# A change to a kernel

A Trainium2 kernel in raw Bass. Each change is traced through the code before it is run; then its result is given, and at the end why.

## The inputs

From the reference program:

~~~python
kernel_name = 'mk_seq_preln_d1_jaxref_r8_5d7cf7'
~~~

The reference program's inputs, by name, type and shape:

~~~text
L0_attn_hidden_states: float32 [32, 256, 128]
L0_attn_Wq: float32 [128, 128]
L0_attn_Wk: float32 [128, 128]
L0_attn_Wv: float32 [128, 128]
L0_attn_Wg: float32 [128, 128]
L0_attn_Wo: float32 [128, 128]
L0_attn_lepe_w: float32 [128, 1, 5]
L0_attn_lepe_b: float32 [128]
L0_ffn_kernel: bfloat16 [128, 128]
L0_ffn_input_scale: float32 [1]
L0_ffn_kernel_scale: float32 [1]
L0_ffn_bias: bfloat16 [128]
~~~

## The kernel

This version passes the check below. Parts that the changes do not touch are left out, as marked.

~~~python
from collections import namedtuple
from contextlib import ExitStack
import concourse.bass as bass
from concourse import mybir
P = 128
D = 128
B, S = 32, 256
H, DK = 8, 16
HALF = DK // 2
TAPS = 5
EPS = 1e-5
ROPE_BASE = 10000.0
TPB = S // P
BPU = 2
TPU = TPB * BPU
U = B // BPU
W = TPU * P
DEN = H
NW = D + DEN
LAG = 4
UNROLL = 4
F32 = mybir.dt.float32
# ... lines 23 to 25 left out
ALU = mybir.AluOpType
ACT = mybir.ActivationFunctionType
Unit = namedtuple("Unit", "n r")
def unit(step, back):
    return Unit(step.n - back, (step.r - back) % UNROLL)
def live(u):
    return not isinstance(u.n, int) or 0 <= u.n < U
def begun(u, back):
    return not isinstance(u.n, int) or u.n >= back
def count(u, back=0):
    n = u.n - back
    return min(n, U - 1) + 1 if isinstance(n, int) else n + 1
def run_steps(eng, step):
    for t in range(UNROLL):
        step(Unit(t, t % UNROLL))
    with eng.Fori(UNROLL, U, UNROLL) as i:
        for k in range(UNROLL):
            step(Unit(i + k, k))
    for t in range(U, U + LAG):
        step(Unit(t, t % UNROLL))
def build(nc, x, wq, wk, wv, wg, wo, lepe_w, lepe_b, ffn_w, s_in, s_k, ffn_b,
          cos_c, sin_c, ident_c, mask_c, hmask_c, sel_c, vrow_c, out):
    ctx = ExitStack()
    with ctx:
        def sb(name, shape, dt=F32):
            return ctx.enter_context(nc.sbuf_tensor(name, shape, dt))
        def ps(name, shape):
            return ctx.enter_context(nc.psum_tensor(name, shape, F32))
        def sem(name):
            return ctx.enter_context(nc.semaphore(name))
# ... lines 56 to 68 left out
        conv_w = sb("conv_w", [P, TAPS])
# ... lines 70 to 79 left out
        qr = sb("qr", [P, W])
        qn = sb("qn", [P, W])
        minus_half = sb("minus_half", [P, TPU])
        minus_one = sb("minus_one", [P, TPU])
        eps = sb("eps", [P, TPU])
        xs = sb("xs", [P, UNROLL, TPU, D])
        st1 = sb("st1", [P, 2, TPU, 6])
        mv1 = sb("mv1", [P, 2, TPU, 2])
        nm1 = sb("nm1", [P, 2, TPU])
        ve1 = sb("ve1", [P, 2, TPU])
        rs1 = sb("rs1", [P, 2, TPU])
        nmr1 = sb("nmr1", [P, 2, TPU])
        h = sb("h", [P, 2, TPU, D])
        hT = sb("hT", [P, 2, W])
        rc = sb("rc", [P, BPU, TPB, 2, D])
        rs = sb("rs", [P, BPU, TPB, 2, D])
        qk = sb("qk", [P, 2, BPU, 2, TPB * 2, D // 2])
        gv = sb("gv", [P, UNROLL, TPU, 2 * D + 1])
        qT = sb("qT", [P, 2, W])
        vT = sb("vT", [P, 2, BPU, S])
# ... lines 100 to 102 left out
        vrow = sb("vrow", [3 * BPU, 2, NW], BF16)
        kvs = sb("kvs", [P, 2, BPU, NW])
        acc = sb("acc", [P, 2, BPU, S])
        rden = sb("rden", [P, TPU, H])
        t1 = sb("t1", [P, TPU, D])
        t2 = sb("t2", [P, 2, TPU, D])
        o = sb("o", [P, 2, TPU, D])
        oT = sb("oT", [P, 2, W])
        x2 = sb("x2", [P, 2, TPU, D])
        st2 = sb("st2", [P, 2, TPU, 6])
        mv2 = sb("mv2", [P, 2, TPU, 2])
        nm2 = sb("nm2", [P, 2, TPU])
        ve2 = sb("ve2", [P, 2, TPU])
        rs2 = sb("rs2", [P, 2, TPU])
        nmr2 = sb("nmr2", [P, 2, TPU])
# ... lines 118 to 136 left out
        x_in = [sem(f"x_in{r}") for r in range(UNROLL)]
# ... lines 138 to 144 left out
        const_set = sem("const_set")
        stats1_done = sem("stats1_done")
        aggr1_done = sem("aggr1_done")
        nm1_done = sem("nm1_done")
        pow1_done = sem("pow1_done")
        rstd1_done = sem("rstd1_done")
        h_done = sem("h_done")
        hT_filled = sem("hT_filled")
        hT_done = sem("hT_done")
# ... lines 154 to 156 left out
        rope_done = [sem(f"rope_done{j}") for j in range(BPU)]
        qk_done = [sem(f"qk_done{j}") for j in range(BPU)]
        vT_filled = sem("vT_filled")
        vT_done = sem("vT_done")
        tap0_done = sem("tap0_done")
        conv_done = [sem(f"conv_done{j}") for j in range(TAPS - 1)]
        vsp1 = sem("vsp1")
        vsp2 = sem("vsp2")
        vsp_done = sem("vsp_done")
        vrow_filled = sem("vrow_filled")
        vrow_done = sem("vrow_done")
        qT_filled = sem("qT_filled")
        qT_done = sem("qT_done")
        kv_filled = sem("kv_filled")
        kvs_done = sem("kvs_done")
        num_filled = sem("num_filled")
# ... lines 173 to 177 left out
        oT_filled = sem("oT_filled")
        oT_done = sem("oT_done")
        proj_filled = sem("proj_filled")
        x2_done = sem("x2_done")
        stats2_done = sem("stats2_done")
        aggr2_done = sem("aggr2_done")
        nm2_done = sem("nm2_done")
        pow2_done = sem("pow2_done")
        rstd2_done = sem("rstd2_done")
        h2_done = sem("h2_done")
        h2T_filled = sem("h2T_filled")
        q8_done = sem("q8_done")
        y_filled = sem("y_filled")
        yb_done = sem("yb_done")
        yc_done = sem("yc_done")
        ob_done = sem("ob_done")
# ... lines 194 to 197 left out
        def _(sp):
            def load_x(u):
                if begun(u, UNROLL):
                    sp.wait_ge(x2_done, count(u, UNROLL))
                sp.dma_start(xs[:, u.r], x_v[u.n]).then_inc(x_in[u.r], 16)
            def store(u):
                if not live(u):
                    return
                sp.wait_ge(ob_done, count(u))
                sp.dma_start(out_v[u.n], ob[:, u.r % 2]).then_inc(ob_free[u.r % 2], 16)
            load_x(Unit(0, 0))
            def step(t):
                if live(unit(t, 4)):
                    store(unit(t, 4))
                if live(unit(t, -1)):
                    load_x(unit(t, -1))
            for t in range(UNROLL):
                step(Unit(t, t))
            with sp.Fori(UNROLL, U - UNROLL, UNROLL) as i:
                for k in range(UNROLL):
                    step(Unit(i + k, k))
            for t in range(U - UNROLL, U + LAG):
                step(Unit(t, t % UNROLL))
            for r in range(2):
                sp.wait_ge(ob_free[r], 16 + 16 * (U // 2))
        @block.scalar
        def _(act):
# ... lines 225 to 232 left out
            for dst, src in loads:
                act.dma_start(dst, src).then_inc(c_in, 16)
            assert len(loads) == N_LOADS
            act.wait_ge(c_in, 16 * N_LOADS)
            def quantise(u):
                act.wait_ge(h2T_filled, count(u))
                if begun(u, 1):
                    act.wait_ge(y_filled, count(u, 1))
                act.nop(nofuse=True)
                nc.scalar.activation(q8[:, u.r % 2], p_h2T, ACT.Copy, scale=rsc[:, 0:1],
                                     saturate=False).then_inc(q8_done, 1)
            def norm1(u):
                if not live(u):
                    return
                s = u.r % 2
                act.wait_ge(rstd1_done, count(u))
                if begun(u, 2):
                    act.wait_ge(hT_filled, count(u, 2))
                for t in range(TPU):
                    last = nc.scalar.activation(h[:, s, t], xs[:, u.r, t], ACT.Identity, scale=rs1[:, s, t:t + 1],
                                                bias=nmr1[:, s, t:t + 1])
                last.then_inc(h_done, 1)
            def norm2(u):
                if not live(u):
                    return
                s = u.r % 2
                act.wait_ge(rstd2_done, count(u))
                if begun(u, 1):
                    act.wait_ge(h2T_filled, count(u, 1))
                for t in range(TPU):
                    last = nc.scalar.activation(h2[:, s, t], x2[:, s, t], ACT.Identity, scale=rs2[:, s, t:t + 1],
                                                bias=nmr2[:, s, t:t + 1])
                last.then_inc(h2_done, 1)
            def quantise_if_small(u):
                if not live(u):
                    return
                with act.If(is_small == 1):
                    quantise(u)
            def move_vT(u):
                if not live(u):
                    return
                act.wait_ge(vT_filled, count(u))
                if begun(u, 2):
                    act.wait_ge(vsp_done, count(u, 2))
                if begun(u, 2):
                    act.wait_ge(conv_done[-1], count(u, 2))
                for j in range(BPU):
                    last = nc.scalar.activation(vT[:, u.r % 2, j], p_vT[:, j], ACT.Copy,
                                                accum_out=vsum[:, u.r % 2, j:j + 1])
                last.then_inc(vT_done, 1)
                if begun(u, 2):
                    act.wait_ge(lepe_filled, count(u, 2))
                nc.scalar.activation(acc[:, u.r % 2], p_vT, ACT.Identity, scale=conv_w[:, TAPS // 2:TAPS // 2 + 1],
                                     bias=conv_b[:, 0:1]).then_inc(tap0_done, 1)
            def move_y(u):
                if not live(u):
                    return
                act.wait_ge(y_filled, count(u))
                if begun(u, 1):
                    act.wait_ge(yc_done, count(u, 1))
                nc.scalar.activation(yb[:, u.r % 2], p_y[:].rearrange("p (t d) -> p t d", t=TPU), ACT.Copy,
                                     scale=ysc[:, 0:1]).then_inc(yb_done, 1)
            def move_qT(u):
                if not live(u):
                    return
                act.wait_ge(qT_filled, count(u))
                if begun(u, 2):
                    act.wait_ge(num_filled, count(u, 2))
                nc.scalar.activation(qT[:, u.r % 2], p_qT[:], ACT.Copy).then_inc(qT_done, 1)
            def move_vrow(u):
                if not live(u):
                    return
                act.wait_ge(vrow_filled, count(u))
                nc.scalar.activation(vrow[:, u.r % 2, 0:D], p_vrow, ACT.Copy).then_inc(vrow_done, 1)
            def move_oT(u):
                if not live(u):
                    return
                act.wait_ge(oT_filled, count(u))
                if begun(u, 1):
                    act.wait_ge(proj_filled, count(u, 1))
                nc.scalar.activation(oT[:, u.r % 2], p_oT, ACT.Copy).then_inc(oT_done, 1)
            def move_hT(u):
                if not live(u):
                    return
                act.wait_ge(hT_filled, count(u))
                if begun(u, 2):
                    act.wait_ge(gv_filled[-1], count(u, 2))
                nc.scalar.activation(hT[:, u.r % 2], p_hT, ACT.Copy).then_inc(hT_done, 1)
            def move_gv(u, j):
                if not live(u):
                    return
                act.wait_ge(gv_filled[j], count(u))
                if begun(u, 3):
                    act.wait_ge(o_done, count(u, 3))
                nc.scalar.activation(gv[:, u.r, TPB * j:TPB * (j + 1), 0:2 * D], p_gv[j][:],
                                     ACT.Copy).then_inc(gv_done[j], 1)
            def step(t):
                move_hT(unit(t, 1))
                move_oT(unit(t, 3))
                move_vT(unit(t, 2))
                move_qT(unit(t, 2))
                move_vrow(unit(t, 2))
                norm2(unit(t, 3))
                move_gv(unit(t, 1), 0)
                quantise_if_small(unit(t, 3))
                move_gv(unit(t, 1), 1)
                move_y(unit(t, 3))
                norm1(unit(t, 0))
            act.wait_ge(w_ready, 1)
            is_small = act.value_load(small[0:1, 0:1], min_val=0, max_val=1)
            run_steps(act, step)
        @block.gpsimd
        def _(pool):
            nc.gpsimd.memset(minus_half[:], -0.5)
            nc.gpsimd.memset(minus_one[:], -1.0)
            nc.gpsimd.memset(eps[:], EPS)
            for r in range(2):
                nc.gpsimd.memset(ob[:, r, 0, 0:1], 0.0).then_inc(ob_free[r], 16)
            nc.gpsimd.memset(gv[:, :, :, 2 * D:2 * D + 1], 1.0).then_inc(const_set, 1)
            pool.wait_ge(const_set, 1)
            def add_rope(u):
                if not live(u):
                    return
                for j in range(BPU):
                    pool.wait_ge(rope_done[j], count(u))
                    if begun(u, 2):
                        pool.wait_ge(kv_filled, count(u, 2))
                    nc.gpsimd.tensor_tensor(
                        qk[:, u.r % 2, j].rearrange("p q t d -> p t q d"),
                        rc[:, j].rearrange("p a h (q d) -> p (a h) q d", q=2),
                        rs[:, j].rearrange("p a h (q d) -> p (a h) q d", q=2), ALU.add).then_inc(qk_done[j], 1)
            def gate(u):
                if not live(u):
                    return
                pool.wait_ge(t2_done, count(u))
                if begun(u, 1):
                    pool.wait_ge(oT_filled, count(u, 1))
                nc.gpsimd.tensor_tensor(o[:, u.r % 2], t2[:, u.r % 2], gv[:, u.r, :, 0:D],
                                        ALU.mult).then_inc(o_done, 1)
            def split_vsum(u):
                if not live(u):
                    return
                s = u.r % 2
                pool.wait_ge(vT_done, count(u))
                if begun(u, 2):
                    pool.wait_ge(vrow_filled, count(u, 2))
                pool.nop(nofuse=True)
                nc.gpsimd.tensor_scalar(vsp[:, s, :, 0], vsum[:, s], 1.0, 0.0, ALU.mult,
                                        ALU.add).then_inc(vsp1, 1)
                pool.wait_ge(vsp1, count(u))
                nc.gpsimd.tensor_tensor(vres[:, s], vsum[:, s], vsp[:, s, :, 0], ALU.subtract)
                nc.gpsimd.tensor_tensor(vsp[:, s, :, 1], vsum[:, s], vsp[:, s, :, 0],
                                        ALU.subtract).then_inc(vsp2, 1)
                pool.wait_ge(vsp2, count(u))
                nc.gpsimd.tensor_tensor(vsp[:, s, :, 2], vres[:, s], vsp[:, s, :, 1],
                                        ALU.subtract).then_inc(vsp_done, 1)
            def rstd(u, mv, nm, ve, rst, nmr, aggr_done, nm_done, pow_done, rstd_done):
                s = u.r % 2
                pool.wait_ge(aggr_done, count(u))
                nc.gpsimd.tensor_tensor(nm[:, s], mv[:, s, :, 0], minus_one[:], ALU.mult)
                nc.gpsimd.tensor_tensor(ve[:, s], mv[:, s, :, 1], eps[:], ALU.add).then_inc(nm_done, 1)
                pool.wait_ge(nm_done, count(u))
                nc.gpsimd.tensor_tensor(rst[:, s], ve[:, s], minus_half[:], ALU.pow).then_inc(pow_done, 1)
                pool.wait_ge(pow_done, count(u))
                nc.gpsimd.tensor_tensor(nmr[:, s], nm[:, s], rst[:, s], ALU.mult).then_inc(rstd_done, 1)
            def rstd1(u):
                if not live(u):
                    return
                if begun(u, 2):
                    pool.wait_ge(h_done, count(u, 2))
                rstd(u, mv1, nm1, ve1, rs1, nmr1, aggr1_done, nm1_done, pow1_done, rstd1_done)
            def rstd2(u):
                if not live(u):
                    return
                if begun(u, 1):
                    pool.wait_ge(h2_done, count(u, 1))
                rstd(u, mv2, nm2, ve2, rs2, nmr2, aggr2_done, nm2_done, pow2_done, rstd2_done)
            def final_sum(u):
                if not live(u):
                    return
                s = u.r % 2
                pool.wait_ge(yc_done, count(u))
                pool.wait_ge(ob_free[s], (u.n - s) * 8 + 16)
                nc.gpsimd.tensor_tensor(ob[:, s], x2[:, s], yc[:, s], ALU.add).then_inc(ob_done, 1)
            def step(t):
                gate(unit(t, 3))
                add_rope(unit(t, 2))
                split_vsum(unit(t, 2))
                rstd2(unit(t, 3))
                final_sum(unit(t, 4))
                rstd1(unit(t, 0))
            run_steps(pool, step)
        @block.vector
        def _(dve):
# ... lines 427 to 462 left out
            def quantise_if_wide(u):
                if not live(u):
                    return
                def link_nth(n, ins):
                    ins.then_inc(rounding[n], 1)
                    dve.wait_ge(rounding[n], count(u))
                    dve.nop(nofuse=True)
                with dve.If(is_small == 0):
                    dve.wait_ge(h2T_filled, count(u))
                    if begun(u, 1):
                        dve.wait_ge(y_filled, count(u, 1))
                    dve.nop(nofuse=True)
                    link_nth(8, nc.vector.tensor_scalar(qv[:], p_h2T, rsc[:, 0:1], None, ALU.mult))
                    round_e4m3fn(q16[:], W, link_nth)
                    nc.vector.tensor_copy(qe[:, 0:1], rsc[:, 0:1]).then_inc(q8_done, 1)
            def rope(u, j):
                if not live(u):
                    return
                dve.wait_ge(qk_filled[j], count(u))
                if begun(u, 1):
                    dve.wait_ge(qk_done[j], count(u, 1))
                nc.vector.tensor_tensor(rc[:, j], p_qk[j][:], cos_t[:].rearrange("p a (h d) -> p a h d", h=2),
                                        ALU.mult)
                nc.vector.tensor_tensor(rs[:, j], p_qk[j][:, :, ::-1, :],
                                        sin_t[:].rearrange("p a (h d) -> p a h d", h=2),
                                        ALU.mult).then_inc(rope_done[j], 1)
# ... lines 489 to 498 left out
            def add_lepe(u):
                if not live(u):
                    return
                dve.wait_ge(lepe_filled, count(u))
                dve.wait_ge(t1_done, count(u))
                if begun(u, 2):
                    dve.wait_ge(o_done, count(u, 2))
                nc.vector.tensor_tensor(t2[:, u.r % 2], t1[:], p_lepe[:], ALU.add).then_inc(t2_done, 1)
            def stats(u, src, st, mv, stats_done, aggr_done):
                for t in range(TPU):
                    last = nc.vector.bn_stats(st[:, u.r % 2, t], src[:, t])
                last.then_inc(stats_done, 1)
                dve.wait_ge(stats_done, count(u))
                dve.nop(nofuse=True)
                for t in range(TPU):
                    last = nc.vector.bn_aggr(mv[:, u.r % 2, t], st[:, u.r % 2, t])
                last.then_inc(aggr_done, 1)
            def stats1(u):
                if not live(u):
                    return
                dve.wait_ge(x_in[u.r], (u.n - u.r) * (16 // UNROLL) + 16)
                if begun(u, 2):
                    dve.wait_ge(h_done, count(u, 2))
                stats(u, xs[:, u.r], st1, mv1, stats1_done, aggr1_done)
            def conv(u, first, end):
                if not live(u):
                    return
                s = u.r % 2
                if first == 0:
                    dve.wait_ge(vT_done, count(u))
                    dve.wait_ge(tap0_done, count(u))
                for n in range(first, end):
                    k = (0, 1, 3, 4)[n]
                    off = k - TAPS // 2
                    lo, hi = max(0, -off), min(S, S - off)
                    if n:
                        dve.wait_ge(conv_done[n - 1], count(u))
                    part = acc[:, s, :, lo:hi]
                    nc.vector.scalar_tensor_tensor(out=part, in0=vT[:, s, :, lo + off:hi + off],
                                                   scalar=conv_w[:, k:k + 1], in1=part, op0=ALU.mult,
                                                   op1=ALU.add).then_inc(conv_done[n], 1)
            def mask_kv(u):
                if not live(u):
                    return
                s = u.r % 2
                dve.wait_ge(kv_filled, count(u))
                if begun(u, 2):
                    dve.wait_ge(num_filled, count(u, 2))
                nc.vector.tensor_tensor(kvs[:, s, :, 0:D], p_kv[:, :, 0:D],
                                        mask[:].unsqueeze(1).to_broadcast([P, BPU, D]), ALU.mult)
                nc.vector.tensor_tensor(kvs[:, s, :, D:NW], p_kv[:, :, D:D + 1].to_broadcast([P, BPU, H]),
                                        hmask[:].unsqueeze(1).to_broadcast([P, BPU, H]),
                                        ALU.mult).then_inc(kvs_done, 1)
            def residual(u):
                if not live(u):
                    return
                s = u.r % 2
                dve.wait_ge(proj_filled, count(u))
                if begun(u, 2):
                    dve.wait_ge(ob_done, count(u, 2))
                nc.vector.tensor_tensor(x2[:, s], xs[:, u.r], p_proj, ALU.add).then_inc(x2_done, 1)
                dve.wait_ge(x2_done, count(u))
                stats(u, x2[:, s], st2, mv2, stats2_done, aggr2_done)
            def add_bias(u):
                if not live(u):
                    return
                s = u.r % 2
                dve.wait_ge(yb_done, count(u))
                nc.vector.tensor_tensor(yc[:, s], yb[:, s], fb[:].unsqueeze(1).to_broadcast([P, TPU, D]),
                                        ALU.add).then_inc(yc_done, 1)
            def step(t):
                rope(unit(t, 2), 0)
                add_bias(unit(t, 4))
                rope(unit(t, 2), 1)
                residual(unit(t, 3))
                conv(unit(t, 2), 0, 2)
                mask_kv(unit(t, 2))
                conv(unit(t, 2), 2, 4)
                divide(unit(t, 2))
                stats1(unit(t, 0))
                quantise_if_wide(unit(t, 3))
                add_lepe(unit(t, 2))
            setup()
            nc.vector.tensor_copy(qe[:, 0:1], ysc[:]).then_inc(w_ready, 1)
# ... lines 583 to 586 left out
        def _(pe):
# ... lines 588 to 597 left out
            def attend(u):
                if not live(u):
                    return
                s = u.r % 2
                pe.wait_ge(qT_done, count(u))
                pe.wait_ge(kvs_done, count(u))
                pe.wait_ge(vrow_done, count(u))
                if begun(u, 1):
                    pe.wait_ge(x2_done, count(u, 1))
                for t in range(TPU):
                    j = t // TPB
                    nc.tensor.matmul(p_num[:, t, 0:NW], qT[:, s, t * P:(t + 1) * P], kvs[:, s, j],
                                     start=True, stop=False)
                    last = nc.tensor.matmul(p_num[:, t, 0:NW], sel[:, j], vrow[:, s], start=False, stop=True)
                last.then_inc(num_filled, 1)
            def transpose_lepe(u):
                if not live(u):
                    return
                s = u.r % 2
                pe.wait_ge(conv_done[-1], count(u))
                if begun(u, 1):
                    pe.wait_ge(oT_done, count(u, 1))
                for t in range(TPU):
                    a = t % TPB
                    last = nc.tensor.transpose(p_lepe[:, t], acc[:, s, t // TPB, a * P:(a + 1) * P], ident[:])
                last.then_inc(lepe_filled, 1)
            def transpose_v(u):
                if not live(u):
                    return
                pe.wait_ge(gv_done[0], count(u))
                pe.wait_ge(gv_done[1], count(u))
                for t in range(TPU):
                    a = t % TPB
                    last = nc.tensor.transpose(p_vT[:, t // TPB, a * P:(a + 1) * P], gv[:, u.r, t, D:2 * D], ident[:])
                last.then_inc(vT_filled, 1)
            def transpose_h(u):
                if not live(u):
                    return
                s = u.r % 2
                pe.wait_ge(h_done, count(u))
                if begun(u, 1):
                    pe.wait_ge(gv_done[1], count(u, 1))
                for t in range(TPU):
                    last = nc.tensor.transpose(p_hT[:, t * P:(t + 1) * P], h[:, s, t], ident[:])
                last.then_inc(hT_filled, 1)
            def transpose_q(u):
# ... lines 644 to 649 left out
                for t in range(TPU):
                    last = nc.tensor.transpose(p_qT[:, t * P:(t + 1) * P], qk_tile(u, 0, t), ident[:])
                last.then_inc(qT_filled, 1)
            def key_value(u):
                if not live(u):
                    return
                if begun(u, 1):
                    pe.wait_ge(t1_done, count(u, 1))
                for t in range(TPU):
                    last = nc.tensor.matmul(p_kv[:, t // TPB, 0:D + 1], qk_tile(u, 1, t), gv[:, u.r, t, D:2 * D + 1],
                                            start=(t % TPB == 0), stop=(t % TPB == TPB - 1))
                last.then_inc(kv_filled, 1)
            def transpose_h2(u):
                if not live(u):
                    return
                s = u.r % 2
                pe.wait_ge(h2_done, count(u))
                pe.wait_ge(qT_done, count(u, -1))
                for t in range(TPU):
                    last = nc.tensor.transpose(p_h2T[:, t * P:(t + 1) * P], h2[:, s, t], identb[:])
                last.then_inc(h2T_filled, 1)
            def vsum_rows(u):
                if not live(u):
                    return
                s = u.r % 2
                pe.wait_ge(vsp_done, count(u))
                pe.wait_ge(rope_done[0], count(u))
                nc.tensor.matmul(p_vrow, vsp[:, s].rearrange("p j c -> p (j c)"), identb[:], start=True,
                                 stop=True).then_inc(vrow_filled, 1)
            def project_h(u, j):
                if not live(u):
                    return
                s = u.r % 2
                pe.wait_ge(hT_done, count(u))
                if begun(u, 1):
                    pe.wait_ge(rope_done[j], count(u, 1))
                if j == 0 and begun(u, 1):
                    pe.wait_ge(tap0_done, count(u, 1))
                    pe.wait_ge(vrow_done, count(u, 1))
                for a in range(TPB):
                    t = TPB * j + a
                    last_qk = nc.tensor.matmul(p_qk[j][:, a].rearrange("p h d -> p (h d)"),
                                               hT[:, s, t * P:(t + 1) * P],
                                               w_qk[:].rearrange("p a q d -> p (a q d)"), start=True, stop=True)
                    last_gv = nc.tensor.matmul(p_gv[j][:, a], hT[:, s, t * P:(t + 1) * P],
                                               w_gv[:].rearrange("p g d -> p (g d)"), start=True, stop=True)
                last_qk.then_inc(qk_filled[j], 1)
                last_gv.then_inc(gv_filled[j], 1)
# ... lines 698 to 705 left out
            def ffn(u):
                if not live(u):
                    return
                s = u.r % 2
                pe.wait_ge(q8_done, count(u))
                pe.nop(nofuse=True)
                def products(q):
                    for t in range(TPU):
                        last = nc.tensor.matmul(p_y[:, t * P:(t + 1) * P], q[:, t * P:(t + 1) * P], fwq[:],
                                                start=True, stop=True)
                    last.then_inc(y_filled, 1)
                with pe.If(is_small == 1):
                    products(q8[:, s])
                with pe.If(is_small == 0):
                    products(q16)
            def project_o(u):
                if not live(u):
                    return
                s = u.r % 2
                pe.wait_ge(oT_done, count(u))
                pe.wait_ge(t1_done, count(u))
                for t in range(TPU):
                    last = nc.tensor.matmul(p_proj[:, t], oT[:, s, t * P:(t + 1) * P], w_o[:], start=True, stop=True)
                last.then_inc(proj_filled, 1)
            def step(t):
                transpose_h(unit(t, 1))
                transpose_o(unit(t, 3))
                project_o(unit(t, 3))
                transpose_v(unit(t, 2))
                transpose_q(unit(t, 2))
                key_value(unit(t, 2))
                vsum_rows(unit(t, 2))
                project_h(unit(t, 1), 0)
                attend(unit(t, 2))
                transpose_h2(unit(t, 3))
                transpose_lepe(unit(t, 2))
                project_h(unit(t, 1), 1)
                ffn(unit(t, 3))
            run_steps(pe, step)
N_LOADS = 18
N_ROUNDING = 9
SMALL = 21.0
_INS = ["L0_attn_hidden_states", "L0_attn_Wq", "L0_attn_Wk", "L0_attn_Wv", "L0_attn_Wg", "L0_attn_Wo",
        "L0_attn_lepe_w", "L0_attn_lepe_b", "L0_ffn_kernel", "L0_ffn_input_scale", "L0_ffn_kernel_scale",
# ... lines 750 to 762 left out
    scale = f32(DK) ** f32(-0.5)
# ... lines 764 to 770 left out
def kernel(**inputs):
# ... lines 772 to 778 left out
    for name, a in named:
        arrays[f"in_{name}_dram"] = a
        args.append(nc.dram_tensor(f"in_{name}_dram", a.shape, _mybir.dt.from_np(a.dtype), kind="ExternalInput").ap())
    args.append(nc.dram_tensor("out_dram", (B, S, D), F32, kind="ExternalOutput").ap())
# ... lines 783 to 786 left out
~~~

## The check

Each version is built for the chip and then run in the instruction-level simulator with its race detector on. The run must end, and the outputs must be finite and agree with the reference within bounds. A version can fail by a data race, a semaphore race, a deadlock, NaN or inf, wrong values, a read of memory that it has not written, or a refusal by the build. The simulator fills memory that was never written with NaN and refuses most reads of bytes that still belong to an earlier tile.

## Change 1, to the kernel above

~~~diff
--- before.py
+++ after.py
@@ -30,6 +30,9 @@
     return Unit(step.n - back, (step.r - back) % UNROLL)
 def live(u):
     return not isinstance(u.n, int) or 0 <= u.n < U
+def reach(k):
+    off = k - TAPS // 2
+    return max(0, -off), min(S, S - off)
 def begun(u, back):
     return not isinstance(u.n, int) or u.n >= back
 def count(u, back=0):
@@ -80,12 +83,9 @@
         qr = sb("qr", [P, W])
         qn = sb("qn", [P, W])
         minus_half = sb("minus_half", [P, TPU])
-        minus_one = sb("minus_one", [P, TPU])
-        eps = sb("eps", [P, TPU])
         xs = sb("xs", [P, UNROLL, TPU, D])
         st1 = sb("st1", [P, 2, TPU, 6])
         mv1 = sb("mv1", [P, 2, TPU, 2])
-        nm1 = sb("nm1", [P, 2, TPU])
         ve1 = sb("ve1", [P, 2, TPU])
         rs1 = sb("rs1", [P, 2, TPU])
         nmr1 = sb("nmr1", [P, 2, TPU])
@@ -103,6 +103,7 @@
         vrow = sb("vrow", [3 * BPU, 2, NW], BF16)
         kvs = sb("kvs", [P, 2, BPU, NW])
         acc = sb("acc", [P, 2, BPU, S])
+        outer = sb("outer", [P, 2, len(OUTER), BPU, S])
         rden = sb("rden", [P, TPU, H])
         t1 = sb("t1", [P, TPU, D])
         t2 = sb("t2", [P, 2, TPU, D])
@@ -111,7 +112,6 @@
         x2 = sb("x2", [P, 2, TPU, D])
         st2 = sb("st2", [P, 2, TPU, 6])
         mv2 = sb("mv2", [P, 2, TPU, 2])
-        nm2 = sb("nm2", [P, 2, TPU])
         ve2 = sb("ve2", [P, 2, TPU])
         rs2 = sb("rs2", [P, 2, TPU])
         nmr2 = sb("nmr2", [P, 2, TPU])
@@ -145,9 +145,9 @@
         const_set = sem("const_set")
         stats1_done = sem("stats1_done")
         aggr1_done = sem("aggr1_done")
-        nm1_done = sem("nm1_done")
+        ve1_done = sem("ve1_done")
         pow1_done = sem("pow1_done")
-        rstd1_done = sem("rstd1_done")
+        nmr1_done = sem("nmr1_done")
         h_done = sem("h_done")
         hT_filled = sem("hT_filled")
         hT_done = sem("hT_done")
@@ -159,7 +159,9 @@
         vT_filled = sem("vT_filled")
         vT_done = sem("vT_done")
         tap0_done = sem("tap0_done")
-        conv_done = [sem(f"conv_done{j}") for j in range(TAPS - 1)]
+        conv_done = [sem(f"conv_done{n}") for n in range(len(INNER))]
+        outer_done = [sem(f"outer_done{n}") for n in range(len(OUTER))]
+        outer_added = [sem(f"outer_added{n}") for n in range(len(OUTER))]
         vsp1 = sem("vsp1")
         vsp2 = sem("vsp2")
         vsp_done = sem("vsp_done")
@@ -181,9 +183,9 @@
         x2_done = sem("x2_done")
         stats2_done = sem("stats2_done")
         aggr2_done = sem("aggr2_done")
-        nm2_done = sem("nm2_done")
+        ve2_done = sem("ve2_done")
         pow2_done = sem("pow2_done")
-        rstd2_done = sem("rstd2_done")
+        nmr2_done = sem("nmr2_done")
         h2_done = sem("h2_done")
         h2T_filled = sem("h2T_filled")
         q8_done = sem("q8_done")
@@ -236,8 +238,6 @@
             act.wait_ge(c_in, 16 * N_LOADS)
             def quantise(u):
                 act.wait_ge(h2T_filled, count(u))
-                if begun(u, 1):
-                    act.wait_ge(y_filled, count(u, 1))
                 act.nop(nofuse=True)
                 nc.scalar.activation(q8[:, u.r % 2], p_h2T, ACT.Copy, scale=rsc[:, 0:1],
                                      saturate=False).then_inc(q8_done, 1)
@@ -245,7 +245,7 @@
                 if not live(u):
                     return
                 s = u.r % 2
-                act.wait_ge(rstd1_done, count(u))
+                act.wait_ge(nmr1_done, count(u))
                 if begun(u, 2):
                     act.wait_ge(hT_filled, count(u, 2))
                 for t in range(TPU):
@@ -256,9 +256,7 @@
                 if not live(u):
                     return
                 s = u.r % 2
-                act.wait_ge(rstd2_done, count(u))
-                if begun(u, 1):
-                    act.wait_ge(h2T_filled, count(u, 1))
+                act.wait_ge(nmr2_done, count(u))
                 for t in range(TPU):
                     last = nc.scalar.activation(h2[:, s, t], x2[:, s, t], ACT.Identity, scale=rs2[:, s, t:t + 1],
                                                 bias=nmr2[:, s, t:t + 1])
@@ -274,22 +272,34 @@
                 act.wait_ge(vT_filled, count(u))
                 if begun(u, 2):
                     act.wait_ge(vsp_done, count(u, 2))
-                if begun(u, 2):
                     act.wait_ge(conv_done[-1], count(u, 2))
                 for j in range(BPU):
                     last = nc.scalar.activation(vT[:, u.r % 2, j], p_vT[:, j], ACT.Copy,
                                                 accum_out=vsum[:, u.r % 2, j:j + 1])
                 last.then_inc(vT_done, 1)
+            def conv_middle(u):
+                if not live(u):
+                    return
+                act.wait_ge(vT_filled, count(u))
                 if begun(u, 2):
                     act.wait_ge(lepe_filled, count(u, 2))
                 nc.scalar.activation(acc[:, u.r % 2], p_vT, ACT.Identity, scale=conv_w[:, TAPS // 2:TAPS // 2 + 1],
                                      bias=conv_b[:, 0:1]).then_inc(tap0_done, 1)
+            def conv_outer(u, n):
+                if not live(u):
+                    return
+                k = OUTER[n]
+                lo, hi = reach(k)
+                off = k - TAPS // 2
+                act.wait_ge(vT_done, count(u))
+                if begun(u, 2):
+                    act.wait_ge(outer_added[n], count(u, 2))
+                nc.scalar.activation(outer[:, u.r % 2, n, :, lo:hi], vT[:, u.r % 2, :, lo + off:hi + off], ACT.Copy,
+                                     scale=conv_w[:, k:k + 1]).then_inc(outer_done[n], 1)
             def move_y(u):
                 if not live(u):
                     return
                 act.wait_ge(y_filled, count(u))
-                if begun(u, 1):
-                    act.wait_ge(yc_done, count(u, 1))
                 nc.scalar.activation(yb[:, u.r % 2], p_y[:].rearrange("p (t d) -> p t d", t=TPU), ACT.Copy,
                                      scale=ysc[:, 0:1]).then_inc(yb_done, 1)
             def move_qT(u):
@@ -303,6 +313,8 @@
                 if not live(u):
                     return
                 act.wait_ge(vrow_filled, count(u))
+                if begun(u, 2):
+                    act.wait_ge(num_filled, count(u, 2))
                 nc.scalar.activation(vrow[:, u.r % 2, 0:D], p_vrow, ACT.Copy).then_inc(vrow_done, 1)
             def move_oT(u):
                 if not live(u):
@@ -327,46 +339,46 @@
                 nc.scalar.activation(gv[:, u.r, TPB * j:TPB * (j + 1), 0:2 * D], p_gv[j][:],
                                      ACT.Copy).then_inc(gv_done[j], 1)
             def step(t):
-                move_hT(unit(t, 1))
+                conv_middle(unit(t, 2))
+                conv_outer(unit(t, 2), 0)
+                conv_outer(unit(t, 2), 1)
+                norm2(unit(t, 4))
+                quantise_if_small(unit(t, 4))
                 move_oT(unit(t, 3))
-                move_vT(unit(t, 2))
+                move_gv(unit(t, 1), 1)
+                move_y(unit(t, 4))
+                norm1(unit(t, 0))
+                move_gv(unit(t, 1), 0)
+                move_vrow(unit(t, 2))
                 move_qT(unit(t, 2))
-                move_vrow(unit(t, 2))
-                norm2(unit(t, 3))
-                move_gv(unit(t, 1), 0)
-                quantise_if_small(unit(t, 3))
-                move_gv(unit(t, 1), 1)
-                move_y(unit(t, 3))
-                norm1(unit(t, 0))
+                move_hT(unit(t, 0))
+                move_vT(unit(t, 1))
             act.wait_ge(w_ready, 1)
             is_small = act.value_load(small[0:1, 0:1], min_val=0, max_val=1)
             run_steps(act, step)
         @block.gpsimd
         def _(pool):
             nc.gpsimd.memset(minus_half[:], -0.5)
-            nc.gpsimd.memset(minus_one[:], -1.0)
-            nc.gpsimd.memset(eps[:], EPS)
             for r in range(2):
                 nc.gpsimd.memset(ob[:, r, 0, 0:1], 0.0).then_inc(ob_free[r], 16)
             nc.gpsimd.memset(gv[:, :, :, 2 * D:2 * D + 1], 1.0).then_inc(const_set, 1)
             pool.wait_ge(const_set, 1)
-            def add_rope(u):
-                if not live(u):
-                    return
-                for j in range(BPU):
-                    pool.wait_ge(rope_done[j], count(u))
-                    if begun(u, 2):
-                        pool.wait_ge(kv_filled, count(u, 2))
-                    nc.gpsimd.tensor_tensor(
-                        qk[:, u.r % 2, j].rearrange("p q t d -> p t q d"),
-                        rc[:, j].rearrange("p a h (q d) -> p (a h) q d", q=2),
-                        rs[:, j].rearrange("p a h (q d) -> p (a h) q d", q=2), ALU.add).then_inc(qk_done[j], 1)
+            def add_rope(u, j):
+                if not live(u):
+                    return
+                pool.wait_ge(rope_done[j], count(u))
+                if begun(u, 2):
+                    pool.wait_ge(kv_filled, count(u, 2))
+                nc.gpsimd.tensor_tensor(
+                    qk[:, u.r % 2, j].rearrange("p q t d -> p t q d"),
+                    rc[:, j].rearrange("p a h (q d) -> p (a h) q d", q=2),
+                    rs[:, j].rearrange("p a h (q d) -> p (a h) q d", q=2), ALU.add).then_inc(qk_done[j], 1)
             def gate(u):
                 if not live(u):
                     return
                 pool.wait_ge(t2_done, count(u))
-                if begun(u, 1):
-                    pool.wait_ge(oT_filled, count(u, 1))
+                if begun(u, 2):
+                    pool.wait_ge(oT_filled, count(u, 2))
                 nc.gpsimd.tensor_tensor(o[:, u.r % 2], t2[:, u.r % 2], gv[:, u.r, :, 0:D],
                                         ALU.mult).then_inc(o_done, 1)
             def split_vsum(u):
@@ -386,27 +398,34 @@
                 pool.wait_ge(vsp2, count(u))
                 nc.gpsimd.tensor_tensor(vsp[:, s, :, 2], vres[:, s], vsp[:, s, :, 1],
                                         ALU.subtract).then_inc(vsp_done, 1)
-            def rstd(u, mv, nm, ve, rst, nmr, aggr_done, nm_done, pow_done, rstd_done):
-                s = u.r % 2
-                pool.wait_ge(aggr_done, count(u))
-                nc.gpsimd.tensor_tensor(nm[:, s], mv[:, s, :, 0], minus_one[:], ALU.mult)
-                nc.gpsimd.tensor_tensor(ve[:, s], mv[:, s, :, 1], eps[:], ALU.add).then_inc(nm_done, 1)
-                pool.wait_ge(nm_done, count(u))
-                nc.gpsimd.tensor_tensor(rst[:, s], ve[:, s], minus_half[:], ALU.pow).then_inc(pow_done, 1)
-                pool.wait_ge(pow_done, count(u))
-                nc.gpsimd.tensor_tensor(nmr[:, s], nm[:, s], rst[:, s], ALU.mult).then_inc(rstd_done, 1)
-            def rstd1(u):
-                if not live(u):
-                    return
+            def pow1(u):
+                if not live(u):
+                    return
+                s = u.r % 2
+                pool.wait_ge(ve1_done, count(u))
                 if begun(u, 2):
                     pool.wait_ge(h_done, count(u, 2))
-                rstd(u, mv1, nm1, ve1, rs1, nmr1, aggr1_done, nm1_done, pow1_done, rstd1_done)
-            def rstd2(u):
-                if not live(u):
-                    return
+                nc.gpsimd.tensor_tensor(rs1[:, s], ve1[:, s], minus_half[:], ALU.pow).then_inc(pow1_done, 1)
+            def pow2(u):
+                if not live(u):
+                    return
+                s = u.r % 2
+                pool.wait_ge(ve2_done, count(u))
                 if begun(u, 1):
                     pool.wait_ge(h2_done, count(u, 1))
-                rstd(u, mv2, nm2, ve2, rs2, nmr2, aggr2_done, nm2_done, pow2_done, rstd2_done)
+                nc.gpsimd.tensor_tensor(rs2[:, s], ve2[:, s], minus_half[:], ALU.pow).then_inc(pow2_done, 1)
+            def sum_outer(u):
+                if not live(u):
+                    return
+                s = u.r % 2
+                pool.wait_ge(conv_done[-1], count(u))
+                for n in range(2):
+                    pool.wait_ge(outer_done[n], count(u))
+                    if n:
+                        pool.wait_ge(outer_added[0], count(u))
+                    lo, hi = reach(OUTER[n])
+                    part = acc[:, s, :, lo:hi]
+                    nc.gpsimd.tensor_tensor(part, part, outer[:, s, n, :, lo:hi], ALU.add).then_inc(outer_added[n], 1)
             def final_sum(u):
                 if not live(u):
                     return
@@ -415,12 +434,14 @@
                 pool.wait_ge(ob_free[s], (u.n - s) * 8 + 16)
                 nc.gpsimd.tensor_tensor(ob[:, s], x2[:, s], yc[:, s], ALU.add).then_inc(ob_done, 1)
             def step(t):
-                gate(unit(t, 3))
-                add_rope(unit(t, 2))
+                pow1(unit(t, 0))
                 split_vsum(unit(t, 2))
-                rstd2(unit(t, 3))
+                sum_outer(unit(t, 2))
                 final_sum(unit(t, 4))
-                rstd1(unit(t, 0))
+                add_rope(unit(t, 1), 0)
+                pow2(unit(t, 3))
+                add_rope(unit(t, 1), 1)
+                gate(unit(t, 2))
             run_steps(pool, step)
         @block.vector
         def _(dve):
@@ -469,8 +490,6 @@
                     dve.nop(nofuse=True)
                 with dve.If(is_small == 0):
                     dve.wait_ge(h2T_filled, count(u))
-                    if begun(u, 1):
-                        dve.wait_ge(y_filled, count(u, 1))
                     dve.nop(nofuse=True)
                     link_nth(8, nc.vector.tensor_scalar(qv[:], p_h2T, rsc[:, 0:1], None, ALU.mult))
                     round_e4m3fn(q16[:], W, link_nth)
@@ -504,39 +523,72 @@
                 if begun(u, 2):
                     dve.wait_ge(o_done, count(u, 2))
                 nc.vector.tensor_tensor(t2[:, u.r % 2], t1[:], p_lepe[:], ALU.add).then_inc(t2_done, 1)
-            def stats(u, src, st, mv, stats_done, aggr_done):
-                for t in range(TPU):
-                    last = nc.vector.bn_stats(st[:, u.r % 2, t], src[:, t])
-                last.then_inc(stats_done, 1)
-                dve.wait_ge(stats_done, count(u))
+            def stats1(u):
+                if not live(u):
+                    return
+                s = u.r % 2
+                dve.wait_ge(x_in[u.r], (u.n - u.r) * (16 // UNROLL) + 16)
+                for t in range(TPU):
+                    last = nc.vector.bn_stats(st1[:, s, t], xs[:, u.r, t])
+                last.then_inc(stats1_done, 1)
+                dve.wait_ge(stats1_done, count(u))
                 dve.nop(nofuse=True)
                 for t in range(TPU):
-                    last = nc.vector.bn_aggr(mv[:, u.r % 2, t], st[:, u.r % 2, t])
-                last.then_inc(aggr_done, 1)
-            def stats1(u):
-                if not live(u):
-                    return
-                dve.wait_ge(x_in[u.r], (u.n - u.r) * (16 // UNROLL) + 16)
+                    last = nc.vector.bn_aggr(mv1[:, s, t], st1[:, s, t])
+                last.then_inc(aggr1_done, 1)
+                dve.wait_ge(aggr1_done, count(u))
+                dve.nop(nofuse=True)
+                nc.vector.tensor_scalar(ve1[:, s], mv1[:, s, :, 1], 1.0, EPS, ALU.mult,
+                                        ALU.add).then_inc(ve1_done, 1)
+            def negate_mean1(u):
+                if not live(u):
+                    return
+                s = u.r % 2
+                dve.wait_ge(pow1_done, count(u))
                 if begun(u, 2):
                     dve.wait_ge(h_done, count(u, 2))
-                stats(u, xs[:, u.r], st1, mv1, stats1_done, aggr1_done)
-            def conv(u, first, end):
-                if not live(u):
-                    return
-                s = u.r % 2
-                if first == 0:
-                    dve.wait_ge(vT_done, count(u))
+                nc.vector.scalar_tensor_tensor(out=nmr1[:, s], in0=mv1[:, s, :, 0], scalar=-1.0, in1=rs1[:, s],
+                                               op0=ALU.mult, op1=ALU.mult).then_inc(nmr1_done, 1)
+            def stats2(u):
+                if not live(u):
+                    return
+                s = u.r % 2
+                dve.wait_ge(x2_done, count(u))
+                for t in range(TPU):
+                    last = nc.vector.bn_stats(st2[:, s, t], x2[:, s, t])
+                last.then_inc(stats2_done, 1)
+                dve.wait_ge(stats2_done, count(u))
+                dve.nop(nofuse=True)
+                for t in range(TPU):
+                    last = nc.vector.bn_aggr(mv2[:, s, t], st2[:, s, t])
+                last.then_inc(aggr2_done, 1)
+                dve.wait_ge(aggr2_done, count(u))
+                dve.nop(nofuse=True)
+                nc.vector.tensor_scalar(ve2[:, s], mv2[:, s, :, 1], 1.0, EPS, ALU.mult,
+                                        ALU.add).then_inc(ve2_done, 1)
+            def negate_mean2(u):
+                if not live(u):
+                    return
+                s = u.r % 2
+                dve.wait_ge(pow2_done, count(u))
+                nc.vector.scalar_tensor_tensor(out=nmr2[:, s], in0=mv2[:, s, :, 0], scalar=-1.0, in1=rs2[:, s],
+                                               op0=ALU.mult, op1=ALU.mult).then_inc(nmr2_done, 1)
+            def conv_inner(u, n):
+                if not live(u):
+                    return
+                s = u.r % 2
+                k = INNER[n]
+                lo, hi = reach(k)
+                off = k - TAPS // 2
+                dve.wait_ge(vT_done, count(u))
+                if n == 0:
                     dve.wait_ge(tap0_done, count(u))
-                for n in range(first, end):
-                    k = (0, 1, 3, 4)[n]
-                    off = k - TAPS // 2
-                    lo, hi = max(0, -off), min(S, S - off)
-                    if n:
-                        dve.wait_ge(conv_done[n - 1], count(u))
-                    part = acc[:, s, :, lo:hi]
-                    nc.vector.scalar_tensor_tensor(out=part, in0=vT[:, s, :, lo + off:hi + off],
-                                                   scalar=conv_w[:, k:k + 1], in1=part, op0=ALU.mult,
-                                                   op1=ALU.add).then_inc(conv_done[n], 1)
+                else:
+                    dve.wait_ge(conv_done[0], count(u))
+                part = acc[:, s, :, lo:hi]
+                nc.vector.scalar_tensor_tensor(out=part, in0=vT[:, s, :, lo + off:hi + off],
+                                               scalar=conv_w[:, k:k + 1], in1=part, op0=ALU.mult,
+                                               op1=ALU.add).then_inc(conv_done[n], 1)
             def mask_kv(u):
                 if not live(u):
                     return
@@ -554,11 +606,7 @@
                     return
                 s = u.r % 2
                 dve.wait_ge(proj_filled, count(u))
-                if begun(u, 2):
-                    dve.wait_ge(ob_done, count(u, 2))
                 nc.vector.tensor_tensor(x2[:, s], xs[:, u.r], p_proj, ALU.add).then_inc(x2_done, 1)
-                dve.wait_ge(x2_done, count(u))
-                stats(u, x2[:, s], st2, mv2, stats2_done, aggr2_done)
             def add_bias(u):
                 if not live(u):
                     return
@@ -567,16 +615,19 @@
                 nc.vector.tensor_tensor(yc[:, s], yb[:, s], fb[:].unsqueeze(1).to_broadcast([P, TPU, D]),
                                         ALU.add).then_inc(yc_done, 1)
             def step(t):
-                rope(unit(t, 2), 0)
+                stats1(unit(t, 0))
+                conv_inner(unit(t, 2), 0)
+                conv_inner(unit(t, 2), 1)
+                negate_mean1(unit(t, 0))
+                rope(unit(t, 1), 1)
+                rope(unit(t, 1), 0)
+                quantise_if_wide(unit(t, 4))
                 add_bias(unit(t, 4))
-                rope(unit(t, 2), 1)
                 residual(unit(t, 3))
-                conv(unit(t, 2), 0, 2)
                 mask_kv(unit(t, 2))
-                conv(unit(t, 2), 2, 4)
+                stats2(unit(t, 3))
                 divide(unit(t, 2))
-                stats1(unit(t, 0))
-                quantise_if_wide(unit(t, 3))
+                negate_mean2(unit(t, 3))
                 add_lepe(unit(t, 2))
             setup()
             nc.vector.tensor_copy(qe[:, 0:1], ysc[:]).then_inc(w_ready, 1)
@@ -614,7 +665,7 @@
                 if not live(u):
                     return
                 s = u.r % 2
-                pe.wait_ge(conv_done[-1], count(u))
+                pe.wait_ge(outer_added[-1], count(u))
                 if begun(u, 1):
                     pe.wait_ge(oT_done, count(u, 1))
                 for t in range(TPU):
@@ -653,6 +704,8 @@
             def key_value(u):
                 if not live(u):
                     return
+                pe.wait_ge(qk_done[0], count(u))
+                pe.wait_ge(qk_done[1], count(u))
                 if begun(u, 1):
                     pe.wait_ge(t1_done, count(u, 1))
                 for t in range(TPU):
@@ -673,7 +726,7 @@
                     return
                 s = u.r % 2
                 pe.wait_ge(vsp_done, count(u))
-                pe.wait_ge(rope_done[0], count(u))
+                pe.wait_ge(rope_done[0], count(u, -1))
                 nc.tensor.matmul(p_vrow, vsp[:, s].rearrange("p j c -> p (j c)"), identb[:], start=True,
                                  stop=True).then_inc(vrow_filled, 1)
             def project_h(u, j):
@@ -685,7 +738,8 @@
                     pe.wait_ge(rope_done[j], count(u, 1))
                 if j == 0 and begun(u, 1):
                     pe.wait_ge(tap0_done, count(u, 1))
-                    pe.wait_ge(vrow_done, count(u, 1))
+                if j == 0 and begun(u, 2):
+                    pe.wait_ge(vrow_done, count(u, 2))
                 for a in range(TPB):
                     t = TPB * j + a
                     last_qk = nc.tensor.matmul(p_qk[j][:, a].rearrange("p h d -> p (h d)"),
@@ -728,21 +782,23 @@
                     last = nc.tensor.matmul(p_proj[:, t], oT[:, s, t * P:(t + 1) * P], w_o[:], start=True, stop=True)
                 last.then_inc(proj_filled, 1)
             def step(t):
-                transpose_h(unit(t, 1))
+                attend(unit(t, 3))
+                project_h(unit(t, 1), 1)
+                project_h(unit(t, 1), 0)
+                transpose_h2(unit(t, 4))
                 transpose_o(unit(t, 3))
+                key_value(unit(t, 2))
+                ffn(unit(t, 4))
                 project_o(unit(t, 3))
-                transpose_v(unit(t, 2))
                 transpose_q(unit(t, 2))
-                key_value(unit(t, 2))
                 vsum_rows(unit(t, 2))
-                project_h(unit(t, 1), 0)
-                attend(unit(t, 2))
-                transpose_h2(unit(t, 3))
+                transpose_h(unit(t, 0))
                 transpose_lepe(unit(t, 2))
-                project_h(unit(t, 1), 1)
-                ffn(unit(t, 3))
+                transpose_v(unit(t, 1))
             run_steps(pe, step)
 N_LOADS = 18
+INNER = (1, 3)
+OUTER = (0, 4)
 N_ROUNDING = 9
 SMALL = 21.0
 _INS = ["L0_attn_hidden_states", "L0_attn_Wq", "L0_attn_Wk", "L0_attn_Wv", "L0_attn_Wg", "L0_attn_Wo",
~~~

### Trace

**Step 1. Hunks.**
- `reach(k)` gives tap ranges; `INNER=(1,3)` and `OUTER=(0,4)` are module names.
- Buffers `minus_one`, `eps`, `nm1`, `nm2` go; `outer` comes (8 KiB per partition). Semaphores `ve*_done`, `nmr*_done`, `outer_done`, `outer_added` come.
- ACT: `quantise`, `norm2` and `move_y` lose waits; `conv_middle` and `conv_outer` are new; `move_vrow` gains `num_filled`; the step is reordered.
- Pool: `pow1`, `pow2`, `sum_outer` are new, `add_rope` is split by j, and `gate` waits two units back.
- DVE: `stats1`, `stats2`, `negate_mean1`, `negate_mean2`, `conv_inner`; `residual` loses `ob_done`.
- PE: `key_value` gains `qk_done`; other waits shift; the step is reordered.

**Step 2. Can the skewed order deadlock?**
DVE at step T runs `divide(unit(t, 2))`, while PE now runs `attend(unit(t, 3))`. So `divide(0)` at DVE step 2 needs PE step 3 (the body of `divide` is left out; it is taken to need `num_filled`).
PE step 2 needs `h_done` of unit 2, whose `nmr1_done` comes from `negate_mean1`, ahead of `divide` in DVE step 2. It needs `outer_added` of unit 0 (Pool step 2, fed by `conv_inner`) and `gv_done` of unit 1 (ACT step 2). `attend(0)` then needs `qT_done`, `vrow_done` (ACT step 2) and `kvs_done` (`mask_kv`, before `divide`).
Middle trip, T=8: `attend(5)` wants `x2_done` count 5, unit 4, from `residual(4)` at DVE step 7, before `divide(5)`. No cycle.

**Step 3. The rest of step T across engines.**
ACT `conv_middle(T-2)` precedes `quantise(T-4)`. PE reaches `transpose_h2(T-4)` after `project_h(T-1,0)`, whose `tap0_done` for T-2 is already given, and whose `hT_done` for T-1 came in ACT step T-1.
`vsum_rows(T-2)` waits `rope_done[0], count(u, -1)`, unit T-1, which is DVE step T and follows `project_h(T-1,0)`. Pool `pow2(T-3)` waits `h2_done` of T-4, an early ACT step-T item. `move_oT(T-3)` needs `gate(T-3)` from Pool step T-1. `load_x(T)` needs `ob_done` of T-5 and `x2_done` of T-4, both from step T-1. All progress.

**Step 4. Tail and symbolic counts.**
At t=16..19 `count` clamps: `vsum_rows(15)` at t=17 asks min(16,15)+1=16, which is reached. In the loop at i=4, `unit(t,4).n` is 0, and the units with `begun(u,2)` have n≥2 or wait for at least 0. Step 19 covers unit 15 of the lag-4 stages.

**Step 5. Does `residual` overwrite `x2` too early?**
`residual(u)` writes slot u%2 at DVE step u+3; `final_sum(u-2)` reads it at Pool step u+2. The removed `ob_done` wait is replaced by `negate_mean2(u-1)` at DVE step u+2, which waits `pow2_done`, incremented by Pool after `final_sum(u-2)`. For u=15: `final_sum(13)` at step 17, `pow2(14)` at step 17 after it, DVE waits there. `norm2(u-2)` is covered by `yb_done` of u-1 in `add_bias`. Closed. `yc` has the same chain.

**Step 6. `yb`, `q8`, `q16`, `h2`.**
`move_y(u)` overwrites what `add_bias(u-2)` read at DVE step u+2; `norm2(u)` already waited `nmr2_done` from step u+3. `quantise(u)` follows `move_y(u-1)`, which waited `y_filled`. Wide path: `q16` is rewritten after `add_bias(u-1)` waited `yb_done`, itself after `y_filled`. `h2` slot reuse: `move_y(u-1)` and `y_filled` come after `transpose_h2(u-1)` on PE.

**Step 7. Statistics.**
`mv1` is now read only on DVE, after `aggr1_done`. `ve1` reuse follows `pow1_done` two units back. `rs1` waits `h_done`, and `ve1_done(u)` follows the old `negate_mean1`. `nmr1` waits `h_done`. `nmr2` has no direct wait, but `pow2(u)` waited `h2_done` of u-1, hence `norm2(u-2)`. The values are -mean·rstd and var+EPS, as before. Closed.

**Step 8. Convolution.**
`reach(0)`=(2,256) with source 0:254, `reach(4)`=(0,254) with source 2:256; `outer` is written and read over the same ranges. Order on `acc`: `tap0_done`, `conv_done[0]`, `conv_done[-1]`, `outer_added[0]`, `outer_added[1]`, then `pe.wait_ge(outer_added[-1], count(u))`. `conv_outer` waits `vT_done` on its own engine. Reuse of `outer` waits `outer_added[n]`, of `acc` waits `lepe_filled`, of `vT` waits `conv_done[-1]`. Pool touches only SBUF here.

**Step 9. `p_vT` now spans two ACT steps.**
`transpose_v(u+1)` at PE step u+2 could hit `conv_middle(u)`. It waits `gv_done[0]` of u+1, and ACT issues `move_gv(u+1,0)` after `conv_middle(u)` in step u+2; ScalarE is strict FIFO. `project_h(u+1,0)` also waits `tap0_done` of u. Closed.

**Step 10. Reordered readers on PE.**
`kv_filled` no longer covers `transpose_q(u-2)`, which now follows `key_value`. `add_rope(u,j)` rewrites `qk` after `rope_done[j]`, which follows `project_h(u,j)` at PE step u+1, behind `transpose_q(u-2)` of step u. Closed.
`project_h` runs 1 then 0, so `gv_filled[-1]` does not cover the j=0 read of `hT`. But `move_gv(u-1,0)` in ACT step u waited `gv_filled[0]` of u-1 before `move_hT(u)`. Closed.

**Step 11. PSUM sharing, declarations left out.**
The PE orders qT(u+1), h2T(u), y(u), qT(u+2) and oT(u), lepe(u+1) stay. `vsum_rows(u)` now sits between `project_h(u+1,0)` and `project_h(u+2,0)`; its wait shifted to `count(u, -1)` and the wait of `project_h` shifted to `vrow_done, count(u, 2)` match.
One order changed: `key_value(u+1)` now precedes `project_o(u)`. Would a shared bank lose kv? In the passing version `key_value(u+1)` followed `project_o(u)` with only `t1_done` printed, while `residual(u)` could still read `p_proj`. The Trainium skill's PSUM page makes any two engines on one bank and quadrant a collision, so the passing version implies separate banks, unless the left-out waits of `transpose_q` cover it. `attend(u+1)` waits both `kvs_done` and `x2_done`.

**Step 12. Remaining slots and space.**
`vrow`, `qT`, `kvs` wait `num_filled` two back. `o` waits `oT_filled` two back, matching its two slots. `t2` waits `o_done`. `gv` has four slots and waits `o_done` three back. Growth of 8 KiB is small beside 208 KiB. Whether left-out lines name `eps` or `minus_one` cannot be seen; no printed line does.

**Step 13. Weighing.**
No fault was found on any printed line. The riskiest new access is `residual` writing `x2` without `ob_done`, closed by `dve.wait_ge(pow2_done, count(u))` in the preceding step. The unseen PSUM layout keeps a remainder of doubt. The forecast is that the version passes.

Verdict before the run: it passes the check (chance of passing: 83 in 100).

### Result

The version passed the check.

## Why change 1 passed

A near version failed with a data race:

~~~text
RaceCondition: Single-core race (core 0)
READ(qk) without proper synchronization with prior op WRITE(qk) which is Pool instruction #12, but this READ is only synchronized with Pool instructions through #11.
Prior Instruction I-608 :  PL TensorTensor wait:S[rope_done0]>=1 out=[dt.float32@qk_set:[[2048, 128], [64, 4], [256, 2], [1, 64]]] in=[dt.float32@rc_set:[[1024, 128], [1, 512]], dt.float32@rs_set:[[1024, 128], [1, 512]]] op=AluOpType.add  update:S[qk_done0]++1
[cut]
~~~

From that version to this one:

~~~diff
--- before.py
+++ after.py
@@ -705,4 +705,6 @@
                 if not live(u):
                     return
+                pe.wait_ge(qk_done[0], count(u))
+                pe.wait_ge(qk_done[1], count(u))
                 if begun(u, 1):
                     pe.wait_ge(t1_done, count(u, 1))
~~~

The easiest place to break was PE's read of `qk` in `key_value`. Pool writes that buffer in `add_rope`, and each write raises `qk_done[j]`. PE's step used to issue `transpose_q` before `key_value`. The opening lines of `transpose_q` are left out, so the passing kernel's protection is likely a `qk_done` wait there. The new order puts `key_value(unit(t, 2))` ahead of `transpose_q(unit(t, 2))`, so a wait inside the latter comes too late.

The version holds because `key_value` now has `pe.wait_ge(qk_done[0], count(u))` and `pe.wait_ge(qk_done[1], count(u))`. The near version differs only by lacking these two lines. Its message names READ(qk) against Pool instruction #12, I-608, a TensorTensor add that waits `rope_done0` >= 1 and updates `qk_done0`. That is `add_rope` for unit 0, j=0. The read was synchronized only through Pool #11. The reading instruction is cut from the message, but it is likely the first `key_value` matmul. PE's earlier wait on `rope_done` in `project_h` orders the DVE products, not the Pool add that follows them.

The rule comes from the message: the read must be ordered after the write that makes its data. The architecture page agrees that engines synchronize only through semaphores. A chip run of either version: not run.

The trace in hindsight. Step 11 is false where it says "One order changed": `attend(u)` used to precede `transpose_lepe(u)` and `project_h(u+1, 1)` on PE and now follows both. This did not decide the result. The deciding point was passed by: step 1 lists that "`key_value` gains `qk_done`", and step 10 notes that `transpose_q` "now follows `key_value`", but step 10 then tests only the overwrite of `qk` by a later `add_rope`. No step checks that unit u's own adds are complete before `key_value` reads them, so the trace's reasons do not close the risk that the near version shows. Steps 2, 11 and 12 rested partly on left-out lines (`divide`, the PSUM declarations, other uses of `eps` and `minus_one`). The pass shows that no deadlock, bank conflict or missing name turned up in the build or the simulator; it does not show that the banks are separate, nor anything about the chip.

To carry over. When a reorder puts one reader of a buffer ahead of another reader on the same engine, check that the engine has already waited for the producer's final write, directly or through another wait, when it reaches the reader that is now first, as well as checking that the buffer is not reused too early.
